# A change to a kernel

A Trainium2 kernel in raw Bass. Each change is traced through the code before it is run; then its result is given, and at the end why.

## The inputs

From the reference program:

~~~python
kernel_name = 'mk_gnn_resnorm_d2_gnn_r32_5ad580'
~~~

The reference program's inputs, by name, type and shape:

~~~text
x: float32 [3125, 64]
src: int32 [100000]
dst: int32 [100000]
edge_attr_16: float32 [100000, 16]
edge_type_4: int32 [100000]
L0_gnn_W1e: float32 [144, 64]
L0_gnn_b1e: float32 [64]
L0_gnn_W2e: float32 [64, 64]
L0_gnn_b2e: float32 [64]
L0_gnn_W1n: float32 [128, 64]
L0_gnn_b1n: float32 [64]
L0_gnn_W2n: float32 [64, 64]
L0_gnn_b2n: float32 [64]
L1_gnn_W0: float32 [4, 64, 64]
L1_gnn_root0: float32 [64, 64]
L1_gnn_b0: float32 [64]
L1_gnn_W1: float32 [4, 64, 64]
L1_gnn_root1: float32 [64, 64]
L1_gnn_b1: float32 [64]
L1_gnn_W2: float32 [4, 64, 64]
L1_gnn_root2: float32 [64, 64]
L1_gnn_b2: float32 [64]
~~~

## The kernel

This version passes the check below. Parts that the changes do not touch are left out, as marked.

~~~python
from contextlib import ExitStack
import concourse.bass as bass
from concourse import mybir
ALU = mybir.AluOpType
ACT = mybir.ActivationFunctionType
X_AXIS = mybir.AxisListType.X
F32 = mybir.dt.float32
BF16 = mybir.dt.bfloat16
I32 = mybir.dt.int32
U32 = mybir.dt.uint32
I16 = mybir.dt.int16
U16 = mybir.dt.uint16
P = 128
HID = 64
EPS = 1e-5
GT = 8
REC = HID + 4
ROW0, ROW1, PLACE, TYPE = HID, HID + 1, HID + 2, HID + 3
PER_BANK = 512 // REC
def gnn_kernel(nc, x, src, dst, edge_attr, edge_type, W1e, b1e, W2e, b2e, W1n, b1n, W2n, b2n,
               rel_w, rel_root, rel_b, out):
    N = x.shape[0]
    E, ED = edge_attr.shape
    R = rel_w[0].shape[0]
    NB = -(-N // P)
    NP = NB * P
    LAST = N - (NB - 1) * P
    EP = 125
    EC = E // EP
    EG = EC // GT
    TILES = (E + NB * (P - 1)) // P
    NG = -(-TILES // GT)
    QUADS = NG // 4
    GP = GT - 1
    LAST_TILES = TILES - (NG - 1) * GT
    BANKS = -(-NB // PER_BANK)
    CH = -(-NB // 4)
    LAYERS = 3
    assert EP * EC == E and EG % 2 == 0 and NG % 4 == 1 and GT * ED == P and R == 4
    recs = nc.dram_tensor("recs", [NG * GT * P, REC], F32, kind="Internal").ap()
    table0 = nc.dram_tensor("table0", [NP, HID], F32, kind="Internal").ap()
    table1 = nc.dram_tensor("table1", [NP * R, HID], F32, kind="Internal").ap()
    src_rows = nc.dram_tensor("src_rows", [NG, P], I16, kind="Internal").ap()
    recs_by_group = recs.rearrange("(g p j) w -> p g (j w)", p=P, j=GT)
    last_tile_src = recs.rearrange("(g p j) w -> g p j w", p=P, j=GT)[:, :, GT - 1, ROW0:ROW0 + 1]
    def chunk(c):
        return range(4 * c, min(4 * c + 4, NB))
    with ExitStack() as ctx:
        def sb(name, shape, dt=F32):
            return ctx.enter_context(nc.sbuf_tensor(name, shape, dt))
        def ps(name, shape, dt=F32):
            return ctx.enter_context(nc.psum_tensor(name, shape, dt))
        def sem(name):
            return ctx.enter_context(nc.semaphore(name))
# ... lines 55 to 57 left out
        before = sb("before", [P, P])
# ... lines 59 to 63 left out
        node_grid = sb("node_grid", [P, NB, P], I16)
# ... lines 65 to 74 left out
        w2n = sb("w2n", [HID, HID])
        b1n_c = sb("b1n_c", [HID, 1])
        b2n_c = sb("b2n_c", [HID, 1])
        w_rel = [sb(f"w_rel{l}", [HID, R + 1, HID]) for l in range(LAYERS)]
        b_rel = [sb(f"b_rel{l}", [P, HID]) for l in range(LAYERS)]
        xn = sb("xn", [P, NB, HID])
        x1 = sb("x1", [P, NB, HID])
# ... lines 82 to 88 left out
        arena2 = sb("arena2", [P, 8 * EC + 1664])
# ... lines 90 to 93 left out
        weight = arena2[:, 0:NG * GT * R].rearrange("p (t r) -> p t r", r=R)
        def edge_row(k, dt=F32):
            return arena2[0:EP, k * EC:(k + 1) * EC].bitcast(dt)
        src_i, dst_i, type_i, part_i = (edge_row(k, I32) for k in range(4))
        block_f, rank, slot_f = (edge_row(k) for k in range(4, 7))
        slot_i = edge_row(7, I32)
        mean_t = arena2[0:HID + 1, 0:NP]
        hidden = arena2[0:HID, NP:2 * NP]
        mean_n = arena2[:, 2 * NP:2 * NP + NB * (HID + 1)].rearrange("p (b w) -> p b w", b=NB)
        arena3 = sb("arena3", [P, 4 * EC])
        meta = arena3[0:EP, :].rearrange("p (e w) -> p e w", w=4)
        meta_i = meta.bitcast(I32)
        src_onehot = [arena3[:, s * NB * P // 2:(s + 1) * NB * P // 2].bitcast(BF16)
                      .rearrange("p (b e) -> p b e", b=NB) for s in range(2)]
        arena4 = sb("arena4", [P, NB * 3 * HID // 2])
        addr = arena4[0:EP, 0:EC].bitcast(I32)
        src_split = arena4[:].bitcast(BF16).rearrange("p (b k f) -> p b k f", b=NB, k=3)
# ... lines 111 to 117 left out
        off_i = sb("off_i", [P, GT], I32)
        offsets = sb("offsets", [1, NG * GT], I32)
        ea = [sb(f"ea{s}", [EP, P]) for s in range(2)]
        ea_t = [sb(f"ea_t{s}", [P, EP]) for s in range(2)]
        addr_out = [sb(f"addr_out{s}", [EP, GT], I32) for s in range(2)]
        rec_in = [sb(f"rec_in{s}", [P, GT, REC]) for s in range(4)]
        src_in = [sb(f"src_in{s}", [P, P], I16) for s in range(4)]
        src_cols = sb("src_cols", [NG, P], I32)
        src_cols16 = sb("src_cols16", [NG, P], I16)
        rows = [sb(f"rows{s}", [P, GP, HID]) for s in range(2)]
        src_row = [sb(f"src_row{s}", [P, 2 * HID]) for s in range(2)]
        src_t = [sb(f"src_t{s}", [HID, P]) for s in range(2)]
        by_type = [sb(f"by_type{s}", [P, R, HID]) for s in range(2)]
        onehot_b = [sb(f"onehot_b{s}", [P, GT, P], BF16) for s in range(2)]
        onehot = [sb(f"onehot{s}", [P, GT, P]) for s in range(2)]
        onehot_t = [sb(f"onehot_t{s}", [P, GT, P]) for s in range(2)]
        z = [sb(f"z{s}", [P, GT, HID]) for s in range(2)]
        msg = [sb(f"msg{s}", [P, GT, REC]) for s in range(2)]
        rec_out = [msg[s][0:EP, :, :] for s in range(2)]
        no_edge = rec_in[3]
        is_type = [sb(f"is_type{s}", [P, GT, R]) for s in range(2)]
        share = [sb(f"share{s}", [P, GT]) for s in range(2)]
        sums = ps("sums", [P, BANKS * 512])
        sums_v = sums[:].rearrange("p (a b) -> p a b", a=BANKS)
        work = [ps(f"work{k}", [P, 512]) for k in range(4)]
        turned = work[0][:].bitcast(BF16)
        src_ps = work[1]
        gathered_ps = [work[2 + s] for s in range(2)]
        def bank_blocks(c):
            return range(PER_BANK * c, min(PER_BANK * c + PER_BANK, NB))
        def bank_view(t, c, a, b):
            n = len(bank_blocks(c))
            return t[:, c, 0:n * REC].rearrange("p (i w) -> p i w", w=REC)[:, :, a:b]
# ... lines 151 to 153 left out
        weights_in = sem("weights_in")
        zeroed = sem("zeroed")
        rel_in = sem("rel_in")
        x_in = sem("x_in")
        edges_in = sem("edges_in")
        recs_blank = sem("recs_blank")
        dve_step = sem("dve_step")
# ... lines 161 to 180 left out
        rel_mm = sem("rel_mm")
# ... lines 182 to 200 left out
        src_cols_in = sem("src_cols_in")
        src_rows_stored = sem("src_rows_stored")
        src_onehot_made = sem("src_onehot_made")
        src_gathered = sem("src_gathered")
        src_out = sem("src_out")
        src_cols_cast = sem("src_cols_cast")
        src_turned = sem("src_turned")
        src_t_out = sem("src_t_out")
# ... lines 209 to 213 left out
        onehot_t_out = sem("onehot_t_out")
        terms_gathered = sem("terms_gathered")
# ... lines 216 to 219 left out
        def done(n, start=2):
            return n + 1 + start
        def reusable(n):
            return n + 1
        RECS = 4
        USES = [QUADS + 1, QUADS, QUADS, QUADS]
        ROWS_LAYER = [16 * (GP * 2 * QUADS + LAST_TILES), 16 * GP * 2 * QUADS]
        def rows_landed(l, i, u, nt):
            return ROWS_LAYER[u % 2] * l + 16 * GP * (2 * i + u // 2) + 16 * nt
        def groups(eng, body):
            with eng.Fori(0, QUADS) as i:
                for u in range(4):
                    body(i, u, GP)
            body(QUADS, 0, LAST_TILES)
        def staged_groups(eng, ahead, body, body_first=False, before=None):
            ahead(0, 0)
            with eng.Fori(0, QUADS) as i:
# ... lines 237 to 249 left out
        def _(sp):
            for t, a in ((dst_i, dst), (src_i, src), (type_i, edge_type)):
                sp.dma_start(t, a.rearrange("(p e) -> p e", p=EP)).then_inc(edges_in, 16)
            sp.wait_ge(zeroed, 1)
            sp.dma_start(xn[:, 0:NB - 1, :],
                         x[0:(NB - 1) * P, :].rearrange("(b p) f -> p b f", p=P)).then_inc(x_in, 16)
            sp.dma_start(xn[0:LAST, NB - 1, :], x[(NB - 1) * P:N, :]).then_inc(x_in, 16)
            attr = edge_attr.rearrange("(p e) f -> p (e f)", p=EP)
            def load_attr(g, s):
                sp.wait_ge(ea_turned, g + 1)
                sp.dma_start(ea[s][:], attr[:, bass.ds(g * P, P)]).then_inc(ea_in[s], 16)
            def store_table0(l):
                sp.wait_ge(src_terms_out, CH * (l + 1))
                sp.dma_start(table0.rearrange("(b p) f -> p b f", p=P), hn[:]).then_inc(table_stored, 16)
            store_table0(0)
            sp.wait_ge(off_ready, 1)
            sp.dma_start(offsets[0:1, :], off_i[0:NG, :]).then_inc(offsets_in, 16)
            with sp.Fori(0, EG // 2) as i:
                for s in range(2):
                    load_attr(2 * i + s, s)
            for s in range(2):
                sp.wait_ge(rec_stored[s], 16 * GT * (EG // 2))
            sp.dma_start(src_cols[:].bitcast(F32).unsqueeze(2), last_tile_src,
                         allow_slow_non_contiguous=True).then_inc(src_cols_in, 16)
            sp.wait_ge(src_cols_cast, 1)
            sp.dma_start(src_rows, src_cols16[:]).then_inc(src_rows_stored, 16)
            sp.wait_ge(src_rows_stored, 16)
            for l in range(2 * LAYERS):
                if 0 < l < LAYERS:
                    store_table0(l)
                if l >= LAYERS:
                    k = l - LAYERS
                    sp.wait_ge(y_out, NB * (k + 1))
                    sp.dma_start(table1.rearrange("(b p r) f -> p b (r f)", p=P, r=R),
                                 y_rows).then_inc(table_stored, 16)
                def load_group(i, u, nt, l=l):
                    g = 4 * i + u
                    sp.wait_ge(rec_used, done(l * NG + g - 4, RECS))
                    sp.dma_start(rec_in[u][:].rearrange("p j w -> p (j w)"),
                                 recs_by_group[:, bass.ds(g, 1), :].rearrange("p a w -> p (a w)")
                                 ).then_inc(rec_loaded[u], 16)
                    sp.dma_start(src_in[u][:], src_rows[bass.ds(g, 1), :].to_broadcast([P, P])
                                 ).then_inc(rec_loaded[u], 16)
                groups(sp, load_group)
            sp.wait_ge(normed, 2)
            sp.dma_start(out[0:(NB - 1) * P, :].rearrange("(b p) f -> p b f", p=P),
                         hn[:, 0:NB - 1, :]).then_inc(stored, 16)
            sp.dma_start(out[(NB - 1) * P:N, :], hn[0:LAST, NB - 1, :]).then_inc(stored, 16)
            sp.wait_ge(stored, 32)
        @block.gpsimd
        def _(pool):
# ... lines 301 to 319 left out
            for l in range(2 * LAYERS):
# ... lines 321 to 323 left out
                def gather(i, u, nt, l=l):
                    n = l * NG + 4 * i + u
                    s = u % 2
                    pool.wait_ge(rec_used, done(n - 2, RECS))
                    pool.wait_ge(rec_loaded[u], 32 * (l * USES[u] + i + 1))
                    pool.sem_inc(gather_go, 1)
                    for j in range(nt):
                        pool.indirect_dma_start(
                            rows[s][:, j, :], None, table,
                            bass.IndirectOffsetOnAxis(ap=rec_in[u][:, j, field:field + 1].bitcast(U32), axis=0)
                        ).then_inc(rows_in[s], 16)
                groups(pool, gather)
        @block.scalar
        def _(act):
# ... lines 338 to 348 left out
            act.dma_start(b2n_c[:], b2n.rearrange("(f a) -> f a", a=1)).then_inc(weights_in, 16)
            act.dma_start(recs_by_group, no_edge[:].rearrange("p j w -> p (j w)").unsqueeze(1)
                          .to_broadcast([P, NG, GT * REC])).then_inc(recs_blank, 16)
            for l in range(LAYERS):
                act.dma_start(w_rel[l][:, 0:R, :], rel_w[l].rearrange("r i o -> i r o")).then_inc(rel_in, 16)
                act.dma_start(w_rel[l][:, R, :], rel_root[l]).then_inc(rel_in, 16)
                act.dma_start(b_rel[l][:], rel_b[l].partition_broadcast(P)).then_inc(rel_in, 16)
            def turn_state(t):
                for c in range(CH):
                    w = P * len(chunk(c))
                    act.wait_ge(turn_mm, CH * t + c + 1)
                    act.copy(cat[0:HID, 512 * c:512 * c + w], work[c % 2][0:HID, 0:w]).then_inc(turn_out, 1)
            def source_terms(l):
                for c in range(CH):
                    n = len(chunk(c))
                    act.wait_ge(term_mm, CH * l + c + 1)
                    act.copy(hn[:, 4 * c:4 * c + n, :],
                             work[c % 4][:, 0:P * n].rearrange("p (b w) -> p b w", b=n)[:, :, 0:HID]
                             ).then_inc(src_terms_out, 1)
# ... lines 368 to 371 left out
            with act.Fori(0, EG // 2) as i:
                for s in range(2):
                    g = 2 * i + s
                    act.wait_ge(ea_turned, done(g))
                    act.wait_ge(term_e_mm, reusable(g))
                    act.copy(ea_t[s][:], work[s][:, 0:EP]).then_inc(ea_t_out, 1)
            for l in range(2 * LAYERS):
                if 0 < l < LAYERS:
                    source_terms(l)
                if l >= LAYERS:
# ... lines 382 to 387 left out
                    for b in range(NB):
                        act.wait_ge(rel_mm, NB * k + b + 1)
                        act.copy(y_rows[:, b, :], work[b % 4][:, 0:R * HID]).then_inc(y_out, 1)
                def one_hots(i, u, l=l):
                    n = l * NG + 4 * i + u
                    s = u % 2
                    if l <= LAYERS:
                        act.wait_ge(onehot_turned, done(n))
                        act.wait_ge(terms_gathered, reusable(n))
                        act.copy(onehot_t[s][:].rearrange("p j n -> p (j n)"), turned).then_inc(onehot_t_out, 1)
                    act.wait_ge(onehot_made, done(n))
                    act.wait_ge(summed, reusable(n))
                    act.copy(onehot[s][:], onehot_b[s][:]).then_inc(onehot_out, 1)
                def messages(i, u, nt, l=l):
                    n = l * NG + 4 * i + u
                    s = u % 2
                    if l >= LAYERS:
                        m = n - LAYERS * NG
                        act.wait_ge(src_turned, m + 1)
                        act.wait_ge(terms_gathered, reusable(n))
                        act.copy(src_t[s][:], gathered_ps[s][0:HID, HID:HID + P]).then_inc(src_t_out, 1)
                    if l < LAYERS:
                        act.wait_ge(z_ready, done(n))
                        act.activation(msg[s][:, :, 0:HID], z[s][:], ACT.Silu).then_inc(msg_ready, 1)
                staged_groups(act, one_hots, messages, body_first=l >= LAYERS)
                if l < LAYERS:
                    for c in range(CH):
                        w = P * len(chunk(c))
                        act.wait_ge(mean_turned, CH * l + c + 1)
                        act.copy(mean_t[:, 512 * c:512 * c + w], work[c % 2][0:HID + 1, 0:w]).then_inc(mean_t_out, 1)
                    for c in range(CH):
                        w = P * len(chunk(c))
                        act.wait_ge(agg_mm, CH * l + c + 1)
                        act.copy(cat[HID:P, 512 * c:512 * c + w], work[2 + c % 2][HID:P, 0:w]).then_inc(agg_out, 1)
                    for c in range(CH):
                        w = P * len(chunk(c))
# ... lines 424 to 430 left out
        def _(pe):
# ... lines 432 to 434 left out
            def turn_state(t, nodes):
                for c in range(CH):
                    if c >= 2:
                        pe.wait_ge(turn_out, CH * t + c - 1)
                    for m, b in enumerate(chunk(c)):
                        ins = pe.transpose(work[c % 2][0:HID, m * P:(m + 1) * P], nodes[:, b, :], ident[:])
                    ins.then_inc(turn_mm, 1)
            def terms(l):
                for c in range(CH):
                    if c >= 4:
                        pe.wait_ge(src_terms_out, CH * l + c - 3)
                        pe.wait_ge(dst_terms_out, CH * l + c - 3)
                    for m, b in enumerate(chunk(c)):
                        ins = pe.matmul(work[c % 4][:, m * P:(m + 1) * P], cat[0:HID, b * P:(b + 1) * P],
                                        w_ab[:], start=True, stop=True)
                    ins.then_inc(term_mm, 1)
# ... lines 451 to 453 left out
            pe.matmul(work[0][0:EP, 0:NB], before[0:EP, 0:EP], count[:], start=True, stop=True)
            pe.matmul(work[1][:, 0:NB], ones[0:EP, :], count[:], start=True, stop=True).then_inc(count_mm, 1)
            pe.wait_ge(dve_step, RANKED)
            pe.wait_ge(weights_in, 16 * (GT + 9))
# ... lines 458 to 462 left out
            with pe.Fori(0, EG // 2) as i:
                for s in range(2):
                    g = 2 * i + s
                    pe.wait_ge(ea_in[s], 16 * (i + 1))
                    pe.wait_ge(ea_t_out, reusable(g))
                    pe.transpose(work[s][:, 0:EP], ea[s][:], ident[0:EP, 0:EP]).then_inc(ea_turned, 1)
                    pe.wait_ge(ea_t_out, done(g))
                    pe.wait_ge(rec_made, 3 * g + 1)
                    pe.matmul(work[2 + s][0:EP, :], ea_t[s][:], we8[:].rearrange("p i f -> p (i f)"),
                              start=True, stop=True).then_inc(term_e_mm, 1)
            pe.wait_ge(offsets_in, 16)
            pe.wait_ge(consts_cast, 1)
            pe.wait_ge(rec_made, 3 * EG + 6)
            for l in range(2 * LAYERS):
# ... lines 477 to 482 left out
                if l >= LAYERS:
                    k = l - LAYERS
                    if k == 0:
                        pe.wait_ge(rel_in, 16 * 3 * LAYERS)
                        pe.wait_ge(state_ready, CH * LAYERS)
                        for c in range(-(-NB // 8)):
                            if c >= 2:
                                pe.wait_ge(back_out, c - 1)
                            for m, b in enumerate(range(8 * c, min(8 * c + 8, NB))):
                                ins = pe.transpose(work[c % 2][:, m * HID:(m + 1) * HID],
                                                   cat[0:HID, b * P:(b + 1) * P], ident[0:HID, 0:HID])
                            ins.then_inc(back_mm, 1)
                        pe.wait_ge(normed, 1)
                    else:
                        pe.wait_ge(layer_out, k)
                    turn_state(1 + k, x1 if k == 0 else hn)
                    pe.wait_ge(turn_out, CH * (2 + k))
                    for b in range(NB):
                        if b >= 4:
                            pe.wait_ge(y_out, NB * k + b - 3)
                            pe.wait_ge(root_out, NB * k + b - 3)
                        pe.matmul(work[b % 4][:, 0:(R + 1) * HID], cat[0:HID, b * P:(b + 1) * P],
                                  w_rel[k][:].rearrange("i r o -> i (r o)"), start=True, stop=True).then_inc(rel_mm, 1)
                    pe.wait_ge(y_out, NB * (k + 1))
                    pe.wait_ge(root_out, NB * (k + 1))
                pe.wait_ge(split_ready, l + 1)
                for a in range(BANKS):
                    pe.matmul(sums_v[:, a, :], zeros_b[:, 0:P], zeros_b[:], start=True, stop=True)
                def turn_one_hots(g, u, l=l):
                    n = l * NG + g
                    s = u % 2
                    if l > LAYERS:
                        return
                    pe.wait_ge(onehot_made, done(n))
                    pe.wait_ge(onehot_t_out, done(n - 1))
                    for j in range(GT):
                        ins = pe.transpose(turned[:, j * P:(j + 1) * P], onehot_b[s][:, j, :], ident_b[:])
                    ins.then_inc(onehot_turned, 1)
                def gather_sources(g, u, l=l):
                    n = l * NG + g
                    s = u % 2
                    pe.wait_ge(src_onehot_made, done(n))
                    pe.wait_ge(src_out, done(n - 1))
                    for b in range(NB):
                        ins = pe.matmul(src_ps[:, 0:3 * HID], src_onehot[s][:, b, :],
                                        src_split[:, b, :, :].rearrange("p k f -> p (k f)"),
                                        start=(b == 0), stop=(b == NB - 1))
                    ins.then_inc(src_gathered, 1)
                def tile_offsets(g):
                    loads[0] += 1
                    regs = [pe.alloc_register(f"off{loads[0]}_{j}") for j in range(GT)]
                    pe.load(regs, offsets[0:1, bass.ds(GT * g, GT)])
                    return regs, [pe.snap(r, min_val=0, max_val=512 * (BANKS - 1) + REC * (PER_BANK - 1))
                                  for r in regs]
                def gather_terms(g, u, l=l):
# ... lines 538 to 542 left out
                    if l <= LAYERS:
                        pe.wait_ge(onehot_t_out, done(n))
                        a, w = (0, HID) if l < LAYERS else (HID, R)
                        for j in range(GT):
# ... lines 547 to 550 left out
                    if l < LAYERS:
                        ins.then_inc(terms_gathered, 1)
                    else:
                        pe.wait_ge(src_out, done(n))
                        pe.transpose(gathered_ps[s][:, HID:HID + P], src_row[s][:], ident[:]).then_inc(src_turned, 1)
                def relate(g, u, l=l):
                    n = l * NG + g
                    s = u % 2
                    pe.wait_ge(src_t_out, n - LAYERS * NG + 1)
                    pe.matmul(gathered_ps[s][:, R * HID:2 * R * HID], src_t[s][:],
                              w_rel[l - LAYERS][:, 0:R, :].rearrange("i r o -> i (r o)"),
                              start=True, stop=True).then_inc(terms_gathered, 1)
                def add_up(g, u, l=l):
                    n = l * NG + g
                    s = u % 2
                    regs, off = tile_offsets(g)
                    pe.wait_ge(onehot_out, done(n))
                    pe.wait_ge(msg_ready, done(n))
                    w = REC if l < LAYERS else HID
                    for j in range(GT):
                        ins = pe.matmul(sums[:, bass.ds(off[j], w)], onehot[s][:, j, :], msg[s][:, j, 0:w],
                                        start=False, stop=True, skip_group_check=True)
                    ins.then_inc(summed, 1)
                    for r in regs:
                        pe.free_register(r)
# ... lines 576 to 599 left out
                if l < LAYERS:
# ... lines 601 to 607 left out
                    for c in range(CH):
# ... lines 609 to 612 left out
                        pe.matmul(work[2 + c % 2][:, 0:w], w2e[:], mean_t[:, 512 * c:512 * c + w],
                                  start=True, stop=True).then_inc(agg_mm, 1)
                    for c in range(CH):
                        w = P * len(chunk(c))
# ... lines 617 to 619 left out
                        pe.matmul(work[c % 2][0:HID, 0:w], w1n[:], cat[:, 512 * c:512 * c + w],
                                  start=True, stop=True).then_inc(hidden_mm, 1)
                    for c in range(CH):
                        w = P * len(chunk(c))
# ... lines 624 to 626 left out
                        pe.matmul(work[2 + c % 2][0:HID, 0:w], w2n[:], hidden[:, 512 * c:512 * c + w],
                                  start=True, stop=True).then_inc(delta_mm, 1)
        @block.vector
        def _(dve):
            steps = [0]
            def step(ins):
                steps[0] += 1
                ins.then_inc(dve_step, 1)
                dve.wait_ge(dve_step, steps[0])
# ... lines 636 to 651 left out
            def destination_terms(l):
                for c in range(CH):
                    dve.wait_ge(src_terms_out, CH * l + c + 1)
                    for m, b in enumerate(chunk(c)):
                        at = REC * (b % PER_BANK)
                        ins = dve.tensor_copy(dst_terms[:, b // PER_BANK, at:at + HID],
                                              work[c % 4][:, m * P + HID:(m + 1) * P])
                    ins.then_inc(dst_terms_out, 1)
# ... lines 660 to 699 left out
            def make_records(g, i, s, first):
                dve.wait_ge(term_e_mm, done(g))
                if not first:
                    dve.wait_ge(rec_stored[s], 16 * GT * i)
                dve.tensor_tensor(rec_out[s][:, :, 0:HID],
                                  work[2 + s][0:EP, :].rearrange("p (j f) -> p j f", j=GT),
                                  b1e_all[0:EP, :].unsqueeze(1).to_broadcast([EP, GT, HID]),
                                  ALU.add).then_inc(rec_made, 1)
                dve.tensor_copy(rec_out[s][:, :, HID:REC].bitcast(I32),
                                meta_i[:, bass.ds(GT * g, GT), :]).then_inc(rec_made, 1)
                dve.tensor_copy(addr_out[s][:], addr[:, bass.ds(GT * g, GT)]).then_inc(rec_made, 1)
            dve.sem_inc(rec_made, 6)
            for s in range(2):
# ... lines 713 to 716 left out
            dve.wait_ge(rec_made, 3 * EG + 6)
            for q in (onehot_made, src_onehot_made, src_out, z_ready, msg_ready):
                dve.sem_inc(q, 2)
            dve.sem_inc(rec_used, RECS)
            dve.wait_ge(src_cols_in, 16)
            dve.tensor_copy(src_cols16[:], src_cols[:]).then_inc(src_cols_cast, 1)
            def split(nodes):
                step(dve.tensor_copy(src_split[:, :, 0, :], nodes))
                step(dve.tensor_tensor(v, nodes, src_split[:, :, 0, :], ALU.subtract))
                step(dve.tensor_copy(src_split[:, :, 1, :], v))
                step(dve.tensor_tensor(v, v, src_split[:, :, 1, :], ALU.subtract))
                dve.tensor_copy(src_split[:, :, 2, :], v).then_inc(split_ready, 1)
            def norm(t, res):
                step(dve.tensor_reduce(stat[:, 0, :], v, X_AXIS, ALU.add))
                step(dve.tensor_scalar(stat[:, 0, :], stat[:, 0, :], 1.0 / HID, None, ALU.mult))
                step(dve.tensor_tensor(v, v, stat[:, 0, :].unsqueeze(2).to_broadcast([P, NB, HID]), ALU.subtract))
                step(dve.tensor_tensor(res[:], v, v, ALU.mult))
                dve.tensor_reduce(stat[:, 1, :], res[:], X_AXIS, ALU.add).then_inc(var_ready, 1)
                dve.wait_ge(sd_ready, t)
                step(dve.reciprocal(stat[:, 3, :], stat[:, 2, :]))
                dve.tensor_tensor(res[:], v, stat[:, 3, :].unsqueeze(2).to_broadcast([P, NB, HID]),
                                  ALU.mult).then_inc(normed, 1)
            for l in range(2 * LAYERS):
                if 0 < l < LAYERS:
                    destination_terms(l)
                if l >= LAYERS:
                    k = l - LAYERS
                    if k == 0:
                        for c in range(-(-NB // 8)):
                            n = min(8, NB - 8 * c)
                            dve.wait_ge(back_mm, c + 1)
                            dve.tensor_tensor(v[:, 8 * c:8 * c + n, :],
                                              work[c % 2][:, 0:n * HID].rearrange("p (b f) -> p b f", b=n),
                                              xn[:, 8 * c:8 * c + n, :], ALU.add).then_inc(back_out, 1)
                        dve.wait_ge(back_out, -(-NB // 8))
                        norm(1, x1)
                        dve.wait_ge(rel_in, 16 * 3 * LAYERS)
                    for b in range(NB):
                        dve.wait_ge(y_out, NB * k + b + 1)
                        dve.tensor_tensor(root[:, b, :], work[b % 4][:, R * HID:(R + 1) * HID], b_rel[k][:],
                                          ALU.add).then_inc(root_out, 1)
                dve.wait_ge(src_terms_out, CH * min(l + 1, LAYERS))
                split(hn[:] if l != LAYERS else x1[:])
                def one_hots(i, u, l=l):
# ... lines 761 to 767 left out
                    for j in range(GT):
                        ins = dve.tensor_scalar(onehot_b[s][:, j, :], iota_b[:], rec[:, j, PLACE:PLACE + 1], None,
                                                ALU.is_equal)
                    ins.then_inc(onehot_made, 1)
                    dve.wait_ge(src_gathered, reusable(n))
                    dve.tensor_tensor(src_onehot[s], src_in[u][:].unsqueeze(1).to_broadcast([P, NB, P]),
                                      node_grid[:],
                                      ALU.is_equal).then_inc(src_onehot_made, 1)
                def source_sum(i, u, l=l):
                    n = l * NG + 4 * i + u
                    s = u % 2
                    dve.wait_ge(src_gathered, done(n))
                    if l >= LAYERS:
                        dve.wait_ge(terms_gathered, reusable(n))
                    dve.tensor_reduce(src_row[s][:, 0:HID], src_ps[:, 0:3 * HID].rearrange("p (k f) -> p f k", k=3),
                                      X_AXIS, ALU.add).then_inc(src_out, 1)
                def messages(i, u, nt, l=l):
                    n = l * NG + 4 * i + u
                    s = u % 2
                    rec = rec_in[u]
                    types = rec[:, :, TYPE:TYPE + 1].to_broadcast([P, GT, R])
                    type_row = iota_r[:].unsqueeze(1).to_broadcast([P, GT, R])
                    dve.wait_ge(summed, reusable(n))
                    if l < LAYERS:
                        dve.tensor_tensor(msg[s][:, :, HID:REC], type_row, types, ALU.is_equal)
                        source_sum(i, u)
                        dve.wait_ge(rows_in[s], rows_landed(l, i, u, nt))
                        dve.wait_ge(msg_ready, reusable(n))
                        dve.tensor_tensor(z[s][:, 0:GP, :], rows[s][:], rec[:, 0:GP, 0:HID], ALU.add)
                        dve.wait_ge(src_out, done(n))
                        dve.tensor_tensor(z[s][:, GP, :], src_row[s][:, 0:HID], rec[:, GP, 0:HID],
                                          ALU.add).then_inc(rec_used, 1)
                        dve.wait_ge(terms_gathered, done(n))
                        dve.wait_ge(rec_used, done(n, RECS))
                        dve.tensor_tensor(z[s][:], z[s][:], gathered_ps[s][:].rearrange("p (j f) -> p j f", j=GT),
                                          ALU.add).then_inc(z_ready, 1)
                    else:
                        k = l - LAYERS
                        m = 4 * (n - LAYERS * NG)
                        slots = weight[:, bass.ds(GT * (n - l * NG), GT), :]
                        last = weight[:, bass.ds(GT * (n - l * NG) + GP, 1), :].rearrange("p a r -> p (a r)")
                        if k == 0:
                            dve.tensor_tensor(is_type[s][:], type_row, types, ALU.is_equal).then_inc(share_step, 1)
                            dve.wait_ge(share_step, m + 1)
                            dve.wait_ge(terms_gathered, done(n))
                            dve.tensor_tensor(slots, is_type[s][:],
                                              gathered_ps[s][:, 0:GT * R].rearrange("p (j r) -> p j r", j=GT),
                                              ALU.mult).then_inc(share_step, 1)
                        else:
                            dve.wait_ge(terms_gathered, done(n))
                            dve.sem_inc(share_step, 2)
                        dve.wait_ge(share_step, m + 2)
                        dve.tensor_tensor(by_type[s][:],
                                          gathered_ps[s][:, R * HID:2 * R * HID].rearrange("p (r f) -> p r f", r=R),
                                          last.unsqueeze(2).to_broadcast([P, R, HID]),
                                          ALU.mult).then_inc(z_ready, 1)
                        dve.tensor_reduce(share[s][:], slots, X_AXIS, ALU.add).then_inc(share_step, 1)
                        dve.wait_ge(z_ready, done(n))
                        dve.tensor_reduce(msg[s][:, GP, 0:HID], by_type[s][:].rearrange("p r f -> p f r"),
                                          X_AXIS, ALU.add).then_inc(share_step, 1)
                        dve.wait_ge(share_step, m + 3)
                        dve.wait_ge(rows_in[s], rows_landed(l, i, u, nt))
                        dve.tensor_tensor(msg[s][:, 0:GP, 0:HID], rows[s][:],
                                          share[s][:, 0:GP].unsqueeze(2).to_broadcast([P, GP, HID]),
                                          ALU.mult).then_inc(msg_ready, 1)
                        dve.wait_ge(msg_ready, done(n))
                        dve.sem_inc(rec_used, 1)
                staged_groups(dve, one_hots, messages, before=source_sum if l >= LAYERS else None)
                dve.wait_ge(summed, done(l * NG + NG - 1))
                if l < LAYERS:
# ... lines 838 to 876 left out
RANKED = 11
_L0 = ['L0_gnn_' + n for n in ('W1e', 'b1e', 'W2e', 'b2e', 'W1n', 'b1n', 'W2n', 'b2n')]
_INS = ['x', 'src', 'dst', 'edge_attr_16', 'edge_type_4'] + _L0 + [
    f'L1_gnn_{n}{l}' for n in ('W', 'root', 'b') for l in range(3)]
def kernel(**inputs):
# ... lines 882 to 887 left out
    for name in _INS:
        a = _np.ascontiguousarray(inputs[name])
        arrays[f"in_{name}_dram"] = a
        args.append(nc.dram_tensor(f"in_{name}_dram", a.shape, _mybir.dt.from_np(a.dtype), kind="ExternalInput").ap())
    out = nc.dram_tensor("out_0_dram", args[0].shape, _mybir.dt.float32, kind="ExternalOutput").ap()
# ... lines 893 to 896 left out
~~~

## The check

Each version is built for the chip and then run in the instruction-level simulator with its race detector on. The run must end, and the outputs must be finite and agree with the reference within bounds. A version can fail by a data race, a semaphore race, a deadlock, NaN or inf, wrong values, a read of memory that it has not written, or a refusal by the build. The simulator fills memory that was never written with NaN and refuses most reads of bytes that still belong to an earlier tile. The race detector takes semaphore waits and drains, with what follows from them, as order. Queue order serves between TensorE's matmuls and transposes, except in the row-tile case below; on another engine it does not order a compute instruction's write after an earlier compute instruction's read, whatever the distance. It also counts as data races, when nothing orders them, two engines on one PSUM bank and 32-partition quadrant, reads included; two matmuls from different row tiles of one tiling mode into one bank and quadrant; and two Pool instructions in which different Q7 cores both read or both write the same 16 partitions, the cores being counted from each operand's start partition. A wait on an engine's compute instruction covers its earlier compute instructions. Most reads of SBUF or PSUM bytes last written under another tensor's name are refused, padding included.

## Change 1, to the kernel above

~~~diff
--- before.py
+++ after.py
@@ -40,9 +40,9 @@
     recs = nc.dram_tensor("recs", [NG * GT * P, REC], F32, kind="Internal").ap()
     table0 = nc.dram_tensor("table0", [NP, HID], F32, kind="Internal").ap()
     table1 = nc.dram_tensor("table1", [NP * R, HID], F32, kind="Internal").ap()
-    src_rows = nc.dram_tensor("src_rows", [NG, P], I16, kind="Internal").ap()
+    src_rows = nc.dram_tensor("src_rows", [NG, 2, P], I16, kind="Internal").ap()
     recs_by_group = recs.rearrange("(g p j) w -> p g (j w)", p=P, j=GT)
-    last_tile_src = recs.rearrange("(g p j) w -> g p j w", p=P, j=GT)[:, :, GT - 1, ROW0:ROW0 + 1]
+    tile_src = recs.rearrange("(g p j) w -> g p j w", p=P, j=GT)[:, :, :, ROW0:ROW0 + 1]
     def chunk(c):
         return range(4 * c, min(4 * c + 4, NB))
     with ExitStack() as ctx:
@@ -97,6 +97,8 @@
         src_i, dst_i, type_i, part_i = (edge_row(k, I32) for k in range(4))
         block_f, rank, slot_f = (edge_row(k) for k in range(4, 7))
         slot_i = edge_row(7, I32)
+        w_pair = arena2[:, NG * GT * R:NG * GT * R + (LAYERS - 1) * 2 * R * HID].rearrange(
+            "p (l m w) -> p l m w", l=LAYERS - 1, m=2)
         mean_t = arena2[0:HID + 1, 0:NP]
         hidden = arena2[0:HID, NP:2 * NP]
         mean_n = arena2[:, 2 * NP:2 * NP + NB * (HID + 1)].rearrange("p (b w) -> p b w", b=NB)
@@ -121,16 +123,19 @@
         ea_t = [sb(f"ea_t{s}", [P, EP]) for s in range(2)]
         addr_out = [sb(f"addr_out{s}", [EP, GT], I32) for s in range(2)]
         rec_in = [sb(f"rec_in{s}", [P, GT, REC]) for s in range(4)]
-        src_in = [sb(f"src_in{s}", [P, P], I16) for s in range(4)]
-        src_cols = sb("src_cols", [NG, P], I32)
-        src_cols16 = sb("src_cols16", [NG, P], I16)
+        src_in = [sb(f"src_in{s}", [P, 1 + s % 2, P], I16) for s in range(4)]
+        src_cols = ea[0][0:NG, :].bitcast(I32)
+        src_cols16 = ea[1][0:NG, 0:P // 2].bitcast(I16)
         rows = [sb(f"rows{s}", [P, GP, HID]) for s in range(2)]
         src_row = [sb(f"src_row{s}", [P, 2 * HID]) for s in range(2)]
-        src_t = [sb(f"src_t{s}", [HID, P]) for s in range(2)]
-        by_type = [sb(f"by_type{s}", [P, R, HID]) for s in range(2)]
+        src_t = [sb(f"src_t{s}", [P, P]) for s in range(2)]
+        by_type = [sb(f"by_type{s}", [P, 1 + s, R, HID]) for s in range(2)]
         onehot_b = [sb(f"onehot_b{s}", [P, GT, P], BF16) for s in range(2)]
         onehot = [sb(f"onehot{s}", [P, GT, P]) for s in range(2)]
-        onehot_t = [sb(f"onehot_t{s}", [P, GT, P]) for s in range(2)]
+        onehot_ts = sb("onehot_ts", [P, 2, GT, P])
+        onehot_t = [onehot_ts[:, s, :, :] for s in range(2)]
+        src_onehot_2 = (onehot_ts[:].rearrange("p s j n -> p (s j n)")[:, 0:NB * P // 2].bitcast(BF16)
+                        .rearrange("p (b e) -> p b e", b=NB))
         z = [sb(f"z{s}", [P, GT, HID]) for s in range(2)]
         msg = [sb(f"msg{s}", [P, GT, REC]) for s in range(2)]
         rec_out = [msg[s][0:EP, :, :] for s in range(2)]
@@ -154,6 +159,8 @@
         weights_in = sem("weights_in")
         zeroed = sem("zeroed")
         rel_in = sem("rel_in")
+        pair_zeroed = sem("pair_zeroed")
+        pair_in = sem("pair_in")
         x_in = sem("x_in")
         edges_in = sem("edges_in")
         recs_blank = sem("recs_blank")
@@ -223,9 +230,13 @@
             return n + 1
         RECS = 4
         USES = [QUADS + 1, QUADS, QUADS, QUADS]
-        ROWS_LAYER = [16 * (GP * 2 * QUADS + LAST_TILES), 16 * GP * 2 * QUADS]
+        def by_dma(l, u):
+            return GP - 1 if l > LAYERS and u % 2 else GP
+        def rows_of_layer(l, s):
+            return 16 * (by_dma(l, s) * 2 * QUADS + (LAST_TILES if s == 0 else 0))
         def rows_landed(l, i, u, nt):
-            return ROWS_LAYER[u % 2] * l + 16 * GP * (2 * i + u // 2) + 16 * nt
+            before = sum(rows_of_layer(k, u % 2) for k in range(l))
+            return before + 16 * by_dma(l, u) * (2 * i + u // 2) + 16 * min(nt, by_dma(l, u))
         def groups(eng, body):
             with eng.Fori(0, QUADS) as i:
                 for u in range(4):
@@ -269,14 +280,20 @@
                     load_attr(2 * i + s, s)
             for s in range(2):
                 sp.wait_ge(rec_stored[s], 16 * GT * (EG // 2))
-            sp.dma_start(src_cols[:].bitcast(F32).unsqueeze(2), last_tile_src,
-                         allow_slow_non_contiguous=True).then_inc(src_cols_in, 16)
-            sp.wait_ge(src_cols_cast, 1)
-            sp.dma_start(src_rows, src_cols16[:]).then_inc(src_rows_stored, 16)
-            sp.wait_ge(src_rows_stored, 16)
+            def load_src_cols(m):
+                sp.dma_start(ea[0][0:NG, :].unsqueeze(2), tile_src[:, :, GT - 1 - m, :],
+                             allow_slow_non_contiguous=True).then_inc(src_cols_in, 16)
+            def store_src_rows(m):
+                sp.wait_ge(src_cols_cast, m + 1)
+                sp.dma_start(src_rows[:, m, :], src_cols16).then_inc(src_rows_stored, 16)
+                sp.wait_ge(src_rows_stored, 16 * (m + 1))
+            load_src_cols(0)
+            store_src_rows(0)
             for l in range(2 * LAYERS):
                 if 0 < l < LAYERS:
                     store_table0(l)
+                if l == 2:
+                    store_src_rows(1)
                 if l >= LAYERS:
                     k = l - LAYERS
                     sp.wait_ge(y_out, NB * (k + 1))
@@ -288,9 +305,19 @@
                     sp.dma_start(rec_in[u][:].rearrange("p j w -> p (j w)"),
                                  recs_by_group[:, bass.ds(g, 1), :].rearrange("p a w -> p (a w)")
                                  ).then_inc(rec_loaded[u], 16)
-                    sp.dma_start(src_in[u][:], src_rows[bass.ds(g, 1), :].to_broadcast([P, P])
+                    m = GT - by_dma(l, u)
+                    sp.dma_start(src_in[u][:, 0:m, :], src_rows[bass.ds(g, 1), 0:m, :].to_broadcast([P, m, P])
                                  ).then_inc(rec_loaded[u], 16)
                 groups(sp, load_group)
+                if l == LAYERS:
+                    sp.wait_ge(pair_zeroed, 1)
+                    for k in range(1, LAYERS):
+                        for m in range(2):
+                            sp.dma_start(w_pair[m * HID:(m + 1) * HID, k - 1, 1 - m, :]
+                                         .rearrange("i (r o) -> i r o", r=R),
+                                         rel_w[k].rearrange("r i o -> i r o")).then_inc(pair_in, 16)
+                if l == 0:
+                    load_src_cols(1)
             sp.wait_ge(normed, 2)
             sp.dma_start(out[0:(NB - 1) * P, :].rearrange("(b p) f -> p b f", p=P),
                          hn[:, 0:NB - 1, :]).then_inc(stored, 16)
@@ -327,7 +354,7 @@
                     pool.wait_ge(rec_used, done(n - 2, RECS))
                     pool.wait_ge(rec_loaded[u], 32 * (l * USES[u] + i + 1))
                     pool.sem_inc(gather_go, 1)
-                    for j in range(nt):
+                    for j in range(min(nt, by_dma(l, u))):
                         pool.indirect_dma_start(
                             rows[s][:, j, :], None, table,
                             bass.IndirectOffsetOnAxis(ap=rec_in[u][:, j, field:field + 1].bitcast(U32), axis=0)
@@ -394,7 +421,7 @@
                     if l <= LAYERS:
                         act.wait_ge(onehot_turned, done(n))
                         act.wait_ge(terms_gathered, reusable(n))
-                        act.copy(onehot_t[s][:].rearrange("p j n -> p (j n)"), turned).then_inc(onehot_t_out, 1)
+                        act.copy(onehot_t[s].rearrange("p j n -> p (j n)"), turned).then_inc(onehot_t_out, 1)
                     act.wait_ge(onehot_made, done(n))
                     act.wait_ge(summed, reusable(n))
                     act.copy(onehot[s][:], onehot_b[s][:]).then_inc(onehot_out, 1)
@@ -405,7 +432,8 @@
                         m = n - LAYERS * NG
                         act.wait_ge(src_turned, m + 1)
                         act.wait_ge(terms_gathered, reusable(n))
-                        act.copy(src_t[s][:], gathered_ps[s][0:HID, HID:HID + P]).then_inc(src_t_out, 1)
+                        h = HID * (GT - by_dma(l, u))
+                        act.copy(src_t[s][0:h, :], gathered_ps[s][0:h, HID:HID + P]).then_inc(src_t_out, 1)
                     if l < LAYERS:
                         act.wait_ge(z_ready, done(n))
                         act.activation(msg[s][:, :, 0:HID], z[s][:], ACT.Silu).then_inc(msg_ready, 1)
@@ -495,6 +523,7 @@
                         pe.wait_ge(normed, 1)
                     else:
                         pe.wait_ge(layer_out, k)
+                        pe.wait_ge(pair_in, 16 * 2 * (LAYERS - 1))
                     turn_state(1 + k, x1 if k == 0 else hn)
                     pe.wait_ge(turn_out, CH * (2 + k))
                     for b in range(NB):
@@ -523,10 +552,12 @@
                     s = u % 2
                     pe.wait_ge(src_onehot_made, done(n))
                     pe.wait_ge(src_out, done(n - 1))
-                    for b in range(NB):
-                        ins = pe.matmul(src_ps[:, 0:3 * HID], src_onehot[s][:, b, :],
-                                        src_split[:, b, :, :].rearrange("p k f -> p (k f)"),
-                                        start=(b == 0), stop=(b == NB - 1))
+                    for m in range(GT - by_dma(l, u)):
+                        source_nodes = src_onehot_2 if m else src_onehot[s]
+                        for b in range(NB):
+                            ins = pe.matmul(src_ps[:, m * 3 * HID:(m + 1) * 3 * HID], source_nodes[:, b, :],
+                                            src_split[:, b, :, :].rearrange("p k f -> p (k f)"),
+                                            start=(b == 0), stop=(b == NB - 1))
                     ins.then_inc(src_gathered, 1)
                 def tile_offsets(g):
                     loads[0] += 1
@@ -557,9 +588,14 @@
                     n = l * NG + g
                     s = u % 2
                     pe.wait_ge(src_t_out, n - LAYERS * NG + 1)
-                    pe.matmul(gathered_ps[s][:, R * HID:2 * R * HID], src_t[s][:],
-                              w_rel[l - LAYERS][:, 0:R, :].rearrange("i r o -> i (r o)"),
-                              start=True, stop=True).then_inc(terms_gathered, 1)
+                    if by_dma(l, u) == GP:
+                        pe.matmul(gathered_ps[s][:, R * HID:2 * R * HID], src_t[s][0:HID, :],
+                                  w_rel[l - LAYERS][:, 0:R, :].rearrange("i r o -> i (r o)"),
+                                  start=True, stop=True).then_inc(terms_gathered, 1)
+                    else:
+                        pe.matmul(gathered_ps[s][:], src_t[s][:],
+                                  w_pair[:, l - LAYERS - 1, :, :].rearrange("i m w -> i (m w)"),
+                                  start=True, stop=True).then_inc(terms_gathered, 1)
                 def add_up(g, u, l=l):
                     n = l * NG + g
                     s = u % 2
@@ -718,8 +754,10 @@
             for q in (onehot_made, src_onehot_made, src_out, z_ready, msg_ready):
                 dve.sem_inc(q, 2)
             dve.sem_inc(rec_used, RECS)
-            dve.wait_ge(src_cols_in, 16)
-            dve.tensor_copy(src_cols16[:], src_cols[:]).then_inc(src_cols_cast, 1)
+            def cast_src_cols(m):
+                dve.wait_ge(src_cols_in, 16 * (m + 1))
+                dve.tensor_copy(src_cols16, src_cols).then_inc(src_cols_cast, 1)
+            cast_src_cols(0)
             def split(nodes):
                 step(dve.tensor_copy(src_split[:, :, 0, :], nodes))
                 step(dve.tensor_tensor(v, nodes, src_split[:, :, 0, :], ALU.subtract))
@@ -739,6 +777,8 @@
             for l in range(2 * LAYERS):
                 if 0 < l < LAYERS:
                     destination_terms(l)
+                if l == 1:
+                    cast_src_cols(1)
                 if l >= LAYERS:
                     k = l - LAYERS
                     if k == 0:
@@ -750,6 +790,7 @@
                                               xn[:, 8 * c:8 * c + n, :], ALU.add).then_inc(back_out, 1)
                         dve.wait_ge(back_out, -(-NB // 8))
                         norm(1, x1)
+                        dve.memset(w_pair, 0.0).then_inc(pair_zeroed, 1)
                         dve.wait_ge(rel_in, 16 * 3 * LAYERS)
                     for b in range(NB):
                         dve.wait_ge(y_out, NB * k + b + 1)
@@ -770,16 +811,20 @@
                                                 ALU.is_equal)
                     ins.then_inc(onehot_made, 1)
                     dve.wait_ge(src_gathered, reusable(n))
-                    dve.tensor_tensor(src_onehot[s], src_in[u][:].unsqueeze(1).to_broadcast([P, NB, P]),
-                                      node_grid[:],
-                                      ALU.is_equal).then_inc(src_onehot_made, 1)
+                    for m in range(GT - by_dma(l, u)):
+                        ins = dve.tensor_tensor(src_onehot_2 if m else src_onehot[s],
+                                                src_in[u][:, m:m + 1, :].to_broadcast([P, NB, P]), node_grid[:],
+                                                ALU.is_equal)
+                    ins.then_inc(src_onehot_made, 1)
                 def source_sum(i, u, l=l):
+                    m = GT - by_dma(l, u)
                     n = l * NG + 4 * i + u
                     s = u % 2
                     dve.wait_ge(src_gathered, done(n))
                     if l >= LAYERS:
                         dve.wait_ge(terms_gathered, reusable(n))
-                    dve.tensor_reduce(src_row[s][:, 0:HID], src_ps[:, 0:3 * HID].rearrange("p (k f) -> p f k", k=3),
+                    dve.tensor_reduce(src_row[s][:, 0:m * HID].rearrange("p (m f) -> p m f", m=m),
+                                      src_ps[:, 0:m * 3 * HID].rearrange("p (m k f) -> p m f k", m=m, k=3),
                                       X_AXIS, ALU.add).then_inc(src_out, 1)
                 def messages(i, u, nt, l=l):
                     n = l * NG + 4 * i + u
@@ -805,7 +850,8 @@
                         k = l - LAYERS
                         m = 4 * (n - LAYERS * NG)
                         slots = weight[:, bass.ds(GT * (n - l * NG), GT), :]
-                        last = weight[:, bass.ds(GT * (n - l * NG) + GP, 1), :].rearrange("p a r -> p (a r)")
+                        nd = by_dma(l, u)
+                        last = weight[:, bass.ds(GT * (n - l * NG) + nd, GT - nd), :].rearrange("p a r -> p (a r)")
                         if k == 0:
                             dve.tensor_tensor(is_type[s][:], type_row, types, ALU.is_equal).then_inc(share_step, 1)
                             dve.wait_ge(share_step, m + 1)
@@ -817,18 +863,21 @@
                             dve.wait_ge(terms_gathered, done(n))
                             dve.sem_inc(share_step, 2)
                         dve.wait_ge(share_step, m + 2)
-                        dve.tensor_tensor(by_type[s][:],
-                                          gathered_ps[s][:, R * HID:2 * R * HID].rearrange("p (r f) -> p r f", r=R),
-                                          last.unsqueeze(2).to_broadcast([P, R, HID]),
+                        rows_by_type = by_type[s][:].rearrange("p m r f -> p (m r) f")[:, 0:(GT - nd) * R, :]
+                        dve.tensor_tensor(rows_by_type,
+                                          gathered_ps[s][:, (nd - GP + 1) * R * HID:2 * R * HID]
+                                          .rearrange("p (r f) -> p r f", f=HID),
+                                          last.unsqueeze(2).to_broadcast([P, (GT - nd) * R, HID]),
                                           ALU.mult).then_inc(z_ready, 1)
                         dve.tensor_reduce(share[s][:], slots, X_AXIS, ALU.add).then_inc(share_step, 1)
                         dve.wait_ge(z_ready, done(n))
-                        dve.tensor_reduce(msg[s][:, GP, 0:HID], by_type[s][:].rearrange("p r f -> p f r"),
+                        dve.tensor_reduce(msg[s][:, nd:GT, 0:HID],
+                                          rows_by_type.rearrange("p (m r) f -> p m f r", r=R),
                                           X_AXIS, ALU.add).then_inc(share_step, 1)
                         dve.wait_ge(share_step, m + 3)
                         dve.wait_ge(rows_in[s], rows_landed(l, i, u, nt))
-                        dve.tensor_tensor(msg[s][:, 0:GP, 0:HID], rows[s][:],
-                                          share[s][:, 0:GP].unsqueeze(2).to_broadcast([P, GP, HID]),
+                        dve.tensor_tensor(msg[s][:, 0:nd, 0:HID], rows[s][:, 0:nd, :],
+                                          share[s][:, 0:nd].unsqueeze(2).to_broadcast([P, nd, HID]),
                                           ALU.mult).then_inc(msg_ready, 1)
                         dve.wait_ge(msg_ready, done(n))
                         dve.sem_inc(rec_used, 1)
~~~

### Trace

**Step 1, the diff in order.**
- `src_rows` becomes `[NG, 2, P]`. `tile_src` keeps all eight tiles of a group.
- `w_pair` is a view of `arena2`: 2·2·256 = 1024 columns after `weight`.
- `src_in` of odd slots gets two rows. `src_cols` and `src_cols16` become views of `ea[0]` and `ea[1]`. `src_t` gets 128 partitions and `by_type[1]` doubles. `onehot_t` is now two halves of `onehot_ts`, overlaid by `src_onehot_2`.
- New semaphores: `pair_zeroed`, `pair_in`. `by_dma` is 6 for l > 3 with odd u, else 7, and the `rows_in` counts follow it.
- SP: column loads and row stores happen twice, `src_in` loads have m rows, and `w_pair` is loaded after layer 3.
- Pool gathers fewer rows. ACT copies h partitions. PE waits `pair_in`, gathers up to two sources and relates pairs.
- DVE: second cast, memset, two one-hots, wider `source_sum`, and `nd` slices.

**Step 2, the borrowed `ea` buffers.** Could `load_src_cols(0)` overwrite `ea[0]` while PE still reads it? SP first waits `rec_stored[s]` at 16·GT·(EG//2). Those stores follow `rec_made`, which follows `term_e_mm`, which PE issues after all its transposes. Closed, for `ea[1]` also.
The second round: SP passed `src_cols_cast` ≥ 1 before it issued load 1, so the first cast's read of `ea[0]` is over. SP also passed `src_rows_stored` ≥ 16, so the store has read `ea[1]`. DVE overwrites `ea[1]` only after `src_cols_in` ≥ 32, which needs load 1. The 16 threshold cannot be met by load 1's increments, since SP issues that load behind the cast. The views carry the names `ea0` and `ea1`, under which they are written. `ea[1][0:NG, 0:64]` as I16 gives 128 columns.

**Step 3, can the second round hang?** SP issues load 1 after the layer 0 groups. DVE casts in layer 1 after `destination_terms(1)`. SP waits for cast 2 only at l = 2, after `store_table0(2)`, whose own wait already needs layer 1 finished. No cycle. `src_rows_stored` ≥ 32 then precedes the layer 4 reads of row 1. The layer 1 loads may still be reading row 0, while the store writes row 1: different DRAM bytes.

**Step 4, `src_in` shapes and reuse.** Layer 3, u = 1: m = 1. Layer 4, u = 1: m = 2, destination `[P,2,P]`, source `[1,2,P]` broadcast. Even slots hold one row and always use m = 1. Each group still adds 32 to `rec_loaded[u]`. The refill waits `rec_used` ≥ n+1, i.e. group n−4 done, and the one-hot reads precede that group's increment, with a DVE completion wait between. At a layer edge slot 0 would recur after one group, but `src_terms_out` or `y_out` holds SP until the new layer's tables exist.

**Step 5, `src_onehot_2`.** It is one buffer rather than two. Is that enough? It is used at g = 1, 3, 5, ..., NG−2, so two groups apart. DVE waits `src_gathered` ≥ n+1, with the start of 2 meaning group n−2 is gathered. From g = NG−2 to the next layer's g = 1 the distance is 3, also covered.
The old use of the bytes: ACT writes `onehot_t` only for l ≤ 3, and PE reads it before the `relate` that raises `terms_gathered`. DVE waited `terms_gathered` ≥ done(n) for every layer 3 group, so the first layer 4 write is ordered after both. Size: NB·64 fp32 columns against 2048. The `sums` tensor plus four work banks leave BANKS ≤ 4, so NB ≤ 28 and 1792 fits.

**Step 6, PSUM of the pair.** `src_ps` takes columns 0:192 and 192:384, one bank. The second group's `start=True` clears written bits over the bank; the Trainium skill's page "PSUM — Partial Sum Buffer" says bits are cleared but not data, and the first group is already closed. DVE reads only after the last matmul's `src_gathered`, and PE refills after `src_out` ≥ done(n−1). The reduce turns `(m k f)` into p, m, f, k and writes `[P,2,64]`.

`gathered_ps[s]` receives the transpose at 64:192. ACT copies 128 partitions, then `relate` waits `src_t_out` and writes 0:512, exactly one bank. The transpose copy is finished by then. Its next overwrite depends on a wait in `gather_terms`, partly left out; DVE's only read of the products still signals `z_ready`, as before.

**Step 7, `w_pair` contents.** For m = 0, partitions 0:64 go to block 1; for m = 1, partitions 64:128 go to block 0. Source m = 0 is tile 7 (`GT - 1 - m`), m = 1 is tile 6. So product columns 0:256 are tile 6 and 256:512 tile 7. DVE multiplies by `weight` rows nd = 6, 7 in that order and writes `msg[:, 6:8]`. Order matches. Index `l - LAYERS - 1` is 0 and 1, matching `k - 1`.
Zeros come from the memset; SP waits `pair_zeroed`, and PE waits the full 16·2·2 = 64, which cannot be partly met.

**Step 8, bytes under `w_pair`.** `hidden`, `mean_t` and `mean_n` may overlap. Is the memset too early? DVE has waited `back_mm`, issued by PE behind all its layer 2 matmuls on those operands, and those followed ACT's writes. DVE's own earlier instructions are covered by the steps in `norm`. `weight` ends where `w_pair` begins. The end, 32·NG + 1024, against 64·EG + 1664 leaves room unless NG exceeds 2·EG + 20; with NB ≤ 28, NG is at most about EG + 4. The definition of `y_rows` is left out and no guess is made.

**Step 9, row counts.** Layer 4, s = 1: 6 DMAs per group, 16·6·2·QUADS in the layer. At i = 0, u = 3: 96 + 96 = 192 above the sum of earlier layers, equal to two groups of six. s = 0 keeps 7 and LAST_TILES. The local name `before` hides nothing that this function needs. DVE reads `rows[:, 0:6]`, all gathered.

**Step 10, layer 3 with odd s.** nd = 7: `by_type[1]` is flattened to 8 rows and cut to 4, the product slice is 256:512, and `share` takes 0:7. `src_t[1][0:64]` is written and read. `src_row[1]` columns 64:128 are overwritten for every odd group from layer 4 on, before the transpose, which waits `src_out`. `by_type` reuse is ordered by `share_step` ≥ m+2, which counts all earlier groups. All new DVE operands start at partition 0 with at most three free dims.

**Step 11, space.** Growth is 512 + 1024 − 768 = 768 bytes per partition; the total cannot be formed.

**Step 12, forecast.** No followed line leads to a fault. The riskiest access is the `src_onehot_2` write over `onehot_ts`, closed by `dve.wait_ge(terms_gathered, done(n))` at entry and `dve.wait_ge(src_gathered, reusable(n))` in steady state. Remaining doubt lies in left-out definitions over `arena2` and in the space total. A pass is expected.

Verdict before the run: it passes the check (chance of passing: 83 in 100).

### Result

The version passed the check.

## Why change 1 passed

A near version failed with a data race:

~~~text
PsumBankConflict: PSUM bank conflict (core 0): PE WRITE(work3) and the earlier PE WRITE(work3) both use PSUM bank 7, partitions 0-31, and nothing orders them: the earlier instruction is PE instruction #20670 and engine PE is only synchronized with PE instructions through #20669. PSUM collision: two Tensor Engine matmuls from different row tiles (stationary operands at SBUF partitions 0 and 64, tiling mode 64x128) write the same PSUM bank quadrant (partitions 0-127 and 0-127) without ordering. The PE array runs different row tiles of one tiling mode concurrently; on trn2 this is NRT error 1004 (PSUM_COLLISION) at 4 or more fp32 columns per matmul and silently wrong sums at 1-2 columns.
[cut]
~~~

From that version to this one (the hunks that bear on the fault; 5 others are left out):

~~~diff
--- before.py
+++ after.py
@@ -98,4 +98,6 @@
         block_f, rank, slot_f = (edge_row(k) for k in range(4, 7))
         slot_i = edge_row(7, I32)
+        w_pair = arena2[:, NG * GT * R:NG * GT * R + (LAYERS - 1) * 2 * R * HID].rearrange(
+            "p (l m w) -> p l m w", l=LAYERS - 1, m=2)
         mean_t = arena2[0:HID + 1, 0:NP]
         hidden = arena2[0:HID, NP:2 * NP]
@@ -306,4 +310,11 @@
                                  ).then_inc(rec_loaded[u], 16)
                 groups(sp, load_group)
+                if l == LAYERS:
+                    sp.wait_ge(pair_zeroed, 1)
+                    for k in range(1, LAYERS):
+                        for m in range(2):
+                            sp.dma_start(w_pair[m * HID:(m + 1) * HID, k - 1, 1 - m, :]
+                                         .rearrange("i (r o) -> i r o", r=R),
+                                         rel_w[k].rearrange("r i o -> i r o")).then_inc(pair_in, 16)
                 if l == 0:
                     load_src_cols(1)
@@ -515,4 +524,5 @@
                     else:
                         pe.wait_ge(layer_out, k)
+                        pe.wait_ge(pair_in, 16 * 2 * (LAYERS - 1))
                     turn_state(1 + k, x1 if k == 0 else hn)
                     pe.wait_ge(turn_out, CH * (2 + k))
@@ -579,10 +589,12 @@
                     s = u % 2
                     pe.wait_ge(src_t_out, n - LAYERS * NG + 1)
-                    for m in range(GT - by_dma(l, u)):
-                        half = slice(m * HID, (m + 1) * HID)
-                        ins = pe.matmul(gathered_ps[s][:, (1 - m) * R * HID:(2 - m) * R * HID], src_t[s][half, :],
-                                        w_rel[l - LAYERS][half, 0:R, :].rearrange("i r o -> i (r o)"),
-                                        start=True, stop=True)
-                    ins.then_inc(terms_gathered, 1)
+                    if by_dma(l, u) == GP:
+                        pe.matmul(gathered_ps[s][:, R * HID:2 * R * HID], src_t[s][0:HID, :],
+                                  w_rel[l - LAYERS][:, 0:R, :].rearrange("i r o -> i (r o)"),
+                                  start=True, stop=True).then_inc(terms_gathered, 1)
+                    else:
+                        pe.matmul(gathered_ps[s][:], src_t[s][:],
+                                  w_pair[:, l - LAYERS - 1, :, :].rearrange("i m w -> i (m w)"),
+                                  start=True, stop=True).then_inc(terms_gathered, 1)
                 def add_up(g, u, l=l):
                     n = l * NG + g
@@ -779,5 +791,6 @@
                         dve.wait_ge(back_out, -(-NB // 8))
                         norm(1, x1)
-                        dve.wait_ge(rel_in, 16 * 4 * LAYERS)
+                        dve.memset(w_pair, 0.0).then_inc(pair_zeroed, 1)
+                        dve.wait_ge(rel_in, 16 * 3 * LAYERS)
                     for b in range(NB):
                         dve.wait_ge(y_out, NB * k + b + 1)
~~~

The change could most easily have broken where an odd group from layer 4 on relates two source tiles into one bank. `gathered_ps[1]` is `work[3]`, the tensor in the message.

The near version looped over `half`. It issued one matmul with `src_t[s][half, :]` at partitions 0 to 63 and the next at 64 to 127, both into that bank. The message gives row tiles at SBUF partitions 0 and 64, tiling mode 64x128, writing bank 7 with PE known only through #20669. Queue order does not serve across row tiles of one tiling mode that write one bank and quadrant. That rule comes from the check and the message, and the Trainium skill's PSUM page agrees that software must synchronise them.

This version issues one matmul over 128 contraction rows: `pe.matmul(gathered_ps[s][:], src_t[s][:], ...w_pair...)`. There is no second row tile to collide with.

The values stay right because `w_pair` is block-structured. `dve.memset(w_pair, 0.0)` supplies the zeros, and SP loads after `pair_zeroed`. Source m = 0 (tile 7) meets block 1 (columns 256:512), and m = 1 (tile 6) meets block 0. PE waits `pe.wait_ge(pair_in, 16 * 2 * (LAYERS - 1))`, which is 64, all four loads. The pass is a simulator result; the chip was not run.

The trace in hindsight. The forecast was right. Step 7 carried it: block placement, zeros and the full `pair_in` count of 64 recount correctly. Step 6 found the product to be "exactly one bank" but never asked whether the matmuls into it come from different row tiles, which is the hazard the near run shows. Step 12 instead ranked `src_onehot_2` riskiest. One remark in step 3 is false, without effect on the verdict: the layer 1 loads cannot still be reading row 0 when row 1 is stored. SP stores row 1 only after `store_table0(2)`, whose wait, as the same step says, needs layer 1 finished, and layer 1 cannot finish before its loads have landed. The 192 in step 9, the 28 blocks in step 5 and the 768 bytes in step 11 all recount. Steps 6 and 8 leaned on left-out lines: the wait in `gather_terms` and the definition of `y_rows`. The pass settles both doubts, and the open space total, for the simulator and build only.

To carry over. When a change packs two 64-row contractions into one PSUM bank, check the start partitions of their stationary operands: matmuls from different row tiles of one tiling mode that write one bank and quadrant need a wait or an explicit drain between them, or can be replaced by one full-height matmul over a zero-padded block operand whose zeros and loads are awaited.
